# A change to a kernel

A Trainium2 kernel in raw Bass. Each change is traced through the code before it is run; then its result is given, and at the end why.

## The inputs

From the reference program:

~~~python
kernel_name = 'mk_recurrent_d2_jaxref_r8_50f9f7'
~~~

The reference program's inputs, by name, type and shape:

~~~text
L0_attn_x: float32 [8, 256, 256]
L0_attn_W_qkv: float32 [256, 768]
L0_attn_W_o: float32 [256, 256]
L0_ffn_W1: float32 [1024, 256]
L0_ffn_W2: float32 [256, 1024]
L0_ffn_W3: float32 [1024, 256]
L1_attn_wq: float32 [2048, 256]
L1_attn_wk: float32 [2048, 256]
L1_attn_wv: float32 [2048, 256]
L1_attn_wo: float32 [256, 2048]
L1_attn_q_norm_w: float32 [128]
L1_attn_k_norm_w: float32 [128]
L1_attn_rope_cos: float32 [256, 64]
L1_attn_rope_sin: float32 [256, 64]
L1_ffn_gate_w: float32 [16, 256]
L1_ffn_gate_b: float32 [16]
L1_ffn_w1_shared: float32 [256, 176]
L1_ffn_w2_shared: float32 [176, 256]
L1_ffn_w3_shared: float32 [256, 176]
L1_ffn_w1_routed: float32 [16, 256, 176]
L1_ffn_w2_routed: float32 [16, 176, 256]
L1_ffn_w3_routed: float32 [16, 256, 176]
~~~

## The kernel

This version passes the check below. Parts that the changes do not touch are left out, as marked.

~~~python
import concourse.bass as bass
from concourse import mybir
from contextlib import ExitStack
F32 = mybir.dt.float32
F32R = mybir.dt.float32r
BF16 = mybir.dt.bfloat16
ALU = mybir.AluOpType
ACT = mybir.ActivationFunctionType
AX = mybir.AxisListType
P = 128
NB, T, D = 8, 256, 256
TT, KD = T // P, D // P
NT = NB * TT
H0, E0 = 16, 16
GH = 4
NG = H0 // GH
GR = GH * E0
KR = GR + 2
FF = 1024
NJ = FF // P
# ... lines 21 to 23 left out
NE, TOPK, HE = 16, 4, 176
# ... lines 25 to 28 left out
def build(nc, x, pack_qk, pack_vo, pack_w1, pack_w3, pack_w2, pack_attn, pack_moe, gate_b, q_norm, k_norm,
          rope_cosT, rope_sinT, ident_c, hadamard_c, tri_add_c, tri_mul_c, alibi_q_c, alibi_k_c, head_mask_c, before_c, out):
    ctx = ExitStack()
    with ctx:
        def sem(name):
            return ctx.enter_context(nc.semaphore(name))
# ... lines 35 to 39 left out
        xs_all = sb("x_all", [P, NT, D])
        probT = sb("probT", [P, NB * T], F32R)
        ident = sb("ident", [P, P])
        raw = sb("raw", [P, 2, 2048])
        qk_scale = sb("qk_scale", [P, H1])
        tri_mul = sb("tri_mul", [P, P])
        half_pow = sb("half_pow", [P, 8])
        a_stack = ExitStack()
        def sa(name, shape, dt=F32):
            return sb(name, shape, dt, a_stack)
        wqk_h, wqk_l = sa("wqk_h", [P, KD, NG * P], F32R), sa("wqk_l", [P, KD, NG * P], F32R)
        w1_h, w1_l = sa("w1_h", [P, KD, FF], F32R), sa("w1_l", [P, KD, FF], F32R)
# ... lines 52 to 67 stand in the diff
        pex = sa("pex", [P, 3, GH, P])
        pT0 = sa("pT0", [P, 3, GH, P])
        rden0 = sa("rden0", [P, NG, TT, GH])
        y0 = sa("y0", [P, TT, D])
        th0, hid = sa("th0", [P, 2, T]), sa("hid", [P, 2, T])
        hid_h, hid_l = sa("hid_h", [P, 4, T], F32R), sa("hid_l", [P, 4, T], F32R)
        wvo_h, wvo_l = sa("wvo_h", [P, 1280], F32R), sa("wvo_l", [P, 1280], F32R)
        gate_bias, before = sa("gate_bias", [P, NE]), sa("before", [P, NE, NE])
        st1, mv1, ve1, rs1 = sa("st1", [P, TT, 6]), sa("mv1", [P, TT, 2]), sa("ve1", [P, TT]), sa("rs1", [P, TT])
        waited = sa("waited", [P, 1])
        xn1 = sa("xn1", [P, TT, D])
        yT0h, yT0l = sa("yT0h", [P, KD, T], F32R), sa("yT0l", [P, KD, T], F32R)
        s0 = sa("s0", [P, TT, D])
        gate0 = sa("gate0", [P, TT, D])
        xT1h_c, xT1l_c = sa("xT1h_c", [P, KD, T], F32R), sa("xT1l_c", [P, KD, T], F32R)
        lgT = sa("lgT", [P, T])
        r_th, r_sc = sa("r_th", [P, TT, NE]), sa("r_sc", [P, TT, NE])
        r_gt, r_ge = sa("r_gt", [P, TT, NE, NE]), sa("r_ge", [P, TT, NE, NE])
        r_rank, r_w = sa("r_rank", [P, TT, NE]), sa("r_w", [P, TT, NE])
        r_sum, r_p = sa("r_sum", [P, TT]), sa("r_p", [P, TT, NE])
        r_split = sa("r_split", [P, TT, P], F32R)
# ... lines 89 to 115 left out
        x0_loaded, x_loaded, consts_loaded = sem("x0_loaded"), sem("x_loaded"), sem("consts_loaded")
        ident_loaded, w2_loaded = sem("ident_loaded"), sem("w2_loaded")
        raw_loaded = [sem("raw_loaded0"), sem("raw_loaded1")]
        out_stored = sem("out_stored")
        consts_made, rope_made, pow_made = sem("consts_made"), sem("rope_made"), sem("pow_made")
        wa_hi, wa_lo = sem("wa_hi"), sem("wa_lo")
        fw_step, fw_hi, fw_lo, fw_done, w2_hi, w2_lo = (sem(n) for n in (
            "fw_step", "fw_hi", "fw_lo", "fw_done", "w2_hi", "w2_lo"))
        xT0_ps, qk0_ps, v0_ps, s0_ps, pT0_ps, y0_ps, yT0_ps, o0_ps, up_ps, down_ps = (sem(n) for n in (
            "xT0_ps", "qk0_ps", "v0_ps", "s0_ps", "pT0_ps", "y0_ps", "yT0_ps", "o0_ps", "up_ps", "down_ps"))
        xT1_ps, lgT_ps, lg_ps, probT_ps = (sem(n) for n in ("xT1_ps", "lgT_ps", "lg_ps", "probT_ps"))
        xT0h_sb, v0_sb, exp0, pT0_sb, yT0h_sb, s0_sb, th0_sb, hidh_sb = (sem(n) for n in (
# ... lines 128 to 135 stand in the diff
        xT0l_sb, xT1l_sb, max0, z0_sb, hid_sb, hidl_sb = (sem(n) for n in (
            "xT0l_sb", "xT1l_sb", "max0", "z0_sb", "hid_sb", "hidl_sb"))
        rden0_sb, y0_sb, yT0l_sb, gf_sb, sgf_sb, x1_sb, route, split_sb = (sem(n) for n in (
            "rden0_sb", "y0_sb", "yT0l_sb", "gf_sb", "sgf_sb", "x1_sb", "route", "split_sb"))
        split_hi = sem("split_hi")
        qk1_ps, v1_ps, qT1_ps, kT1_ps, s1_ps, y1_ps, yT1_ps, o1_ps = (sem(n) for n in (
            "qk1_ps", "v1_ps", "qT1_ps", "kT1_ps", "s1_ps", "y1_ps", "yT1_ps", "o1_ps"))
        xs_sb, sq_sb, v1_sb, qT1_sb, tanh1, exp1, yT1h_sb, bw_hi = (sem(n) for n in (
            "xs_sb", "sq_sb", "v1_sb", "qT1_sb", "tanh1", "exp1", "yT1h_sb", "bw_hi"))
        ssq_sb, msq_sb, rstd_sb, qn_sb, masked1 = (sem(n) for n in ("ssq_sb", "msq_sb", "rstd_sb", "qn_sb", "masked1"))
        kT1_sb, rden1_sb, y1_sb, yT1l_sb, acc1, bw_lo, v1_ones = (sem(n) for n in (
            "kT1_sb", "rden1_sb", "y1_sb", "yT1l_sb", "acc1", "bw_lo", "v1_ones"))
        up1_ps, gate_ps, prob_ps, down1_ps, gT_ps = (sem(n) for n in ("up1_ps", "gate_ps", "prob_ps", "down1_ps", "gT_ps"))
        h3_sb, u_sb, th1_sb, wu_sb, z1_sb, z1h_sb, z1l_sb, acc_sb = (sem(n) for n in (
            "h3_sb", "u_sb", "th1_sb", "wu_sb", "z1_sb", "z1h_sb", "z1l_sb", "acc_sb"))
        cw_hi, cw_lo, rows_made, tho_sb, go_sb, so_sb, o_sb_made = (sem(n) for n in (
            "cw_hi", "cw_lo", "rows_made", "tho_sb", "go_sb", "so_sb", "o_sb_made"))
        N_CONST = 12
        def after(eng, s, value):
            if isinstance(value, int) and value <= 0:
                return
            eng.wait_ge(s, value)
        A_LOADS, C_PAIRS = 4, NC // 2
        def raw_ready(eng, n):
# ... lines 160 to 166 stand in the diff
        def _(sp):
            sp.dma_start(xs_all[:, 0:TT, :], x[0].rearrange("(t p) d -> p t d", p=P)).then_inc(x0_loaded, 16)
            sp.dma_start(ident[:], ident_c).then_inc(ident_loaded, 16)
            sp.dma_start(raw[:, 0, 0:KD * NG * P], pack_qk).then_inc(raw_loaded[0], 16)
            for dst, src in ((head_mask, head_mask_c), (tri_add32, tri_add_c),
                             (hadamard, hadamard_c), (tri_mul, tri_mul_c), (before, before_c)):
                sp.dma_start(dst[:], src).then_inc(consts_loaded, 16)
            sp.dma_start(alibi_q, alibi_q_c).then_inc(consts_loaded, 16)
            sp.dma_start(alibi_k, alibi_k_c).then_inc(consts_loaded, 16)
            sp.dma_start(gate_bias[:], gate_b.partition_broadcast(P)).then_inc(consts_loaded, 16)
            sp.dma_start(norm_w[:, 0:1], q_norm).then_inc(consts_loaded, 16)
            sp.dma_start(norm_w[:, 1:2], k_norm).then_inc(consts_loaded, 16)
# ... lines 179 to 198 left out
            def store_norm(b):
                sp.wait_ge(xT1l_sb, b + 1)
                for s, part in enumerate((xT1h_c, xT1l_c)):
                    sp.dma_start(xT1_dram[s, bass.ds(b, 1)].rearrange("a p n -> p (a n)"),
                                 part[:].bitcast(F32).rearrange("p k t -> p (k t)")).then_inc(xT1_stored, 16)
            def load_norm(b):
                sp.wait_ge(xT1_stored, 32 * (b + 1) if b == NB - 1 else 32 * (NB - 1))
                for s, part in enumerate((xT1h, xT1l)):
                    sp.dma_start(part[:, :, b * T:(b + 1) * T].bitcast(F32),
# ... lines 208 to 242 left out
        def _(pe):
# ... lines 244 to 251 left out
                o = banks[0][:, :].rearrange("p (k t) -> p k t", k=KD)
                for t in range(TT):
                    for k in range(KD):
                        last = pe.transpose(o[:, k, t * P:(t + 1) * P], xn0[:, t, k * P:(k + 1) * P], ident[:])
                last.then_inc(xT0_ps, 1)
            def up(b, j):
                n = UP_BANK[j]
                o = banks[n][:, :].rearrange("p (g t) -> p g t", g=2)
                for g, (wh, wl) in enumerate(((w1_h, w1_l), (w3_h, w3_l))):
                    for k in range(KD):
                        last = three(o[:, g, :], wh[:, k, j * P:(j + 1) * P], wl[:, k, j * P:(j + 1) * P],
# ... lines 263 to 268 stand in the diff
                for i, (qt, kt) in enumerate(((0, 0), (1, 0), (1, 1))):
                    o, c = trio[:, i, :], slice(qt * P, (qt + 1) * P)
                    q = [v[0:KR, g, c] for v in (qT0h, qT0l)]
                    k = [v[0:KR, g % 2, :, kt * P:(kt + 1) * P] for v in (kz0h, kz0l)]
                    if qt == kt:
                        pe.matmul(o, ident_b[:], tri_add[:].rearrange("p h k -> p (h k)"), start=True, stop=False)
                    o = o.rearrange("p (h k) -> p h k", h=GH)
                    pe.matmul(o, q[0], k[0], start=qt != kt, stop=False)
                    pe.matmul(o, q[0], k[1], start=False, stop=False)
                    last = pe.matmul(o, q[1], k[0], start=False, stop=True)
                last.then_inc(s0_ps, 1)
            def probs_T(b, g, blocks):
                pe.wait_ge(exp0, 4 * b + g + 1)
                for i in blocks:
                    n = 3 * g + i
                    after(pe, pT0_sb, 12 * b + n - 1)
                    o = more[:, n % 2, :].rearrange("p (h q) -> p h q", h=GH)
                    for h in range(GH):
                        last = pe.transpose(o[:, h, :], pex[:, i, h, :], ident[:])
                    last.then_inc(pT0_ps, 1)
            def mix(b, g):
# ... lines 290 to 293 left out
                o = banks[n][:, 0:TT * GH * (E0 + 1)].rearrange("p (t h e) -> p t h e", t=TT, h=GH)
                for h in range(GH):
                    hh = g * GH + h
# ... lines 297 to 300 left out
            def down(b, j):
                pe.wait_ge(hidl_sb, 8 * b + j + 1)
                o = more[:, 2, :].rearrange("p (t d) -> p t d", t=TT)
                for t in range(TT):
                    c = slice(t * P, (t + 1) * P)
# ... lines 306 to 308 left out
                    last = pe.matmul(o[:, t, :], hid_h[:, j % 4, c], w2_l[:, j, :], start=False, stop=j == NJ - 1,
                                     skip_group_check=True)
                last.then_inc(down_ps, 1)
            def norm_T1(b, n=0):
                pe.wait_ge(xn1_sb, 2 * b + 2)
                o = banks[n][:, :].rearrange("p (k t) -> p k t", k=KD)
                for t in range(TT):
                    for k in range(KD):
                        last = pe.transpose(o[:, k, t * P:(t + 1) * P], xn1[:, t, k * P:(k + 1) * P], ident[:])
                last.then_inc(xT1_ps, 1)
# ... lines 319 to 335 left out
            def out_T(b):
                pe.wait_ge(y0_sb, 4 * b + 4)
                o = banks[0][:, :].rearrange("p (k t) -> p k t", k=KD)
                for tt in range(TT):
                    for k in range(KD):
                        last = pe.transpose(o[:, k, tt * P:(tt + 1) * P], y0[:, tt, k * P:(k + 1) * P], ident[:])
                last.then_inc(yT0_ps, 1)
            def project_out(b):
# ... lines 344 to 346 left out
                for tt in range(TT):
                    for k in range(KD):
                        c = slice(tt * P, (tt + 1) * P)
# ... lines 350 to 353 left out
            def queries_keys(b, pair):
                o = banks[1][:, :].rearrange("p (g t) -> p g t", g=2)
                for n in range(2):
                    c = slice((2 * pair + n) * P, (2 * pair + n + 1) * P)
# ... lines 358 to 361 left out
            def values(b):
                o = banks[0][:, :].rearrange("p (t d) -> p t d", t=TT)
                wv = [w[:, 0:512].rearrange("p (k d) -> p k d", k=KD) for w in (wvo_h, wvo_l)]
                for tt in range(TT):
                    for k in range(KD):
                        c = slice(tt * P, (tt + 1) * P)
# ... lines 368 to 371 left out
            def batch(b, first, final):
# ... lines 373 to 379 left out
                pe.wait_ge(qT0l_sb, 2 * b + 1)
# ... lines 381 to 385 left out
                if first:
                    pe.wait_ge(consts_made, 1)
                    pe.wait_ge(alibi_lo, 2)
# ... lines 389 to 391 left out
                pe.wait_ge(qT0l_sb, 2 * b + 2)
# ... lines 393 to 402 left out
                if not first:
                    norm_T1(t)
                if first:
                    pe.wait_ge(fw_lo, 1)
                    pe.wait_ge(hid_sb, 4)
                    for i in range(4):
                        if i >= 2:
                            pe.wait_ge(w2_lo, i - 1)
                        c = slice(2 * i, 2 * i + 2)
                        o = banks[i % 2][:, :].rearrange("p (j d) -> p j d", j=2)
                        pe.matmul(o, hadamard_r[:], w2_h[:, c, :], start=True, stop=False)
                        pe.matmul(o, hadamard_r[:], w2_l[:, c, :], start=False, stop=True).then_inc(fw_done, 1)
# ... lines 415 to 474 left out
            def project_qk(n, i, tt):
                b, par = i % NB, (i // NB) % 2
                w = [v[:, par, 0:1024].rearrange("p (k c) -> p k c", k=KD) for v in (bw_h, bw_l)]
                c = slice(b * T + tt * P, b * T + (tt + 1) * P)
# ... lines 479 to 483 left out
            def project_v(n, i):
# ... lines 485 to 487 left out
                for tt in range(TT):
                    c = slice(b * T + tt * P, b * T + (tt + 1) * P)
# ... lines 490 to 538 left out
            def project_o(n, i):
# ... lines 540 to 543 left out
                for tt in range(TT):
                    c = slice(tt * P, (tt + 1) * P)
# ... lines 546 to 550 left out
            def unit_pair(w, first):
                for i in range(2 * NB):
# ... lines 553 to 581 left out
                    if first and i == 0:
                        norm_T1(t, 1)
# ... lines 584 to 617 left out
            def hidden_up(m, i):
                par, blk, c, r = (i // 8) % 2, (i % 8) // 2, i % 2, i % 2
                cols = slice(blk * BLK, (blk + 1) * BLK)
                for s, o, read, done in ((0, b1[r], u_sb, up1_ps), (1, b3[r], h3_sb, gate_ps)):
# ... lines 622 to 627 left out
                    last.then_inc(done, 1)
# ... lines 629 to 633 left out
            def hidden_down(m, i):
# ... lines 635 to 639 left out
                for k in range(KD):
                    d = slice(k * P, (k + 1) * P)
# ... lines 642 to 670 left out
                o = banks[n % 2][:, :].rearrange("p (t d) -> p t d", t=TT)
                for t in range(TT):
                    c = (n % 2) * T + t * P
                    for k in range(KD):
                        last = pe.transpose(o[:, t, k * P:(k + 1) * P], g_o[:, k, c:c + P], ident[:])
                last.then_inc(gT_ps, 1)
        @block.scalar
        def _(act):
            raw_ready(act, 0)
            act.activation(wqk_h[:].rearrange("p k c -> p (k c)"), raw[:, 0, 0:KD * NG * P], ACT.Copy).then_inc(wa_hi, 1)
            def norm_T0(b):
                act.wait_ge(xT0_ps, b + 1)
# ... lines 683 to 699 stand in the diff
                    for h in range(GH):
                        c = slice(h * P, (h + 1) * P)
                        if t == 0:
                            o, i = pex[:, 0, h, :], trio[:, 0, c]
                        else:
                            o, i = pex[:, 1:3, h, :], trio[:, 1:3, c]
                        last = act.activation(o, i, ACT.Exp, bias=nmax[:, g, t, h:h + 1])
                last.then_inc(exp0, 1)
            def probs_T(b, g, blocks):
                after(act, y0_ps, 4 * b + g)
                for i in blocks:
                    n = 3 * g + i
                    act.wait_ge(pT0_ps, 12 * b + n + 1)
                    act.activation(pT0[:, i, :, :].rearrange("p h q -> p (h q)"), more[:, n % 2, :], ACT.Copy)\
# ... lines 714 to 719 left out
            def hidden_hi(b, j):
                act.wait_ge(hid_sb, 8 * b + j + 1)
                after(act, down_ps, 8 * b + j - 3)
                act.activation(hid_h[:, j % 4, :], hid[:, j % 2, :], ACT.Copy).then_inc(hidh_sb, 1)
# ... lines 724 to 728 left out
            def norm_T1(b, n=0):
                act.wait_ge(xT1_ps, b + 1)
                after(act, xT1_stored, 32 * b)
                after(act, lgT_ps, b)
                act.activation(xT1h_c[:].rearrange("p k t -> p (k t)"), banks[n][:, :], ACT.Copy).then_inc(xT1h_sb, 1)
            def logits_T(b, n=0):
                act.wait_ge(lgT_ps, b + 1)
                act.activation(lgT[:], banks[n][:, 0:T], ACT.Copy).then_inc(lgT_sb, 1)
# ... lines 737 to 740 left out
            def route_T(b, n=0):
                act.wait_ge(probT_ps, b + 1)
                act.activation(probT[:, bass.ds(b * T, T)], banks[n][:, 0:T], ACT.Copy).then_inc(probT_sb, 1)
            def project_out(b):
                act.wait_ge(o0_ps, b + 1)
                after(act, x1_sb, b)
                act.activation(s0[:].rearrange("p t d -> p (t d)"), banks[0][:, :], ACT.Copy).then_inc(s0_sb, 1)
            def ffn_hi(n, w):
                raw_ready(act, n)
                act.activation(w[:].rearrange("p k c -> p (k c)"), raw[:, n % 2, :], ACT.Copy).then_inc(wa_hi, 1)
            def batch(b, first, final):
                t = b - 1
                if not first:
                    gate_out(t)
# ... lines 755 to 765 stand in the diff
                               ACT.Copy).then_inc(v0_sb, 1)
                if first:
                    ffn_hi(3, w3_h)
                gate_tanh(b, 0)
# ... lines 770 to 789 stand in the diff
                        act.wait_ge(fw_done, i + 1)
                        act.activation(w2_h[:, 2 * i:2 * i + 2, :].rearrange("p j d -> p (j d)"), banks[i % 2][:, :],
                                       ACT.Copy, scale=0.5 * float(FF) ** -0.5).then_inc(w2_hi, 1)
                gate_tanh(b, 4)
                if not first:
                    logits_T(t)
                hidden_hi(b, 4)
                probs_T(b, 1, (0, 1))
                gate_tanh(b, 5)
                probs_T(b, 1, (2,))
                exps(b, 2)
# ... lines 801 to 817 left out
                act.activation(yT0h[:].rearrange("p k t -> p (k t)"), banks[0][:, :], ACT.Copy).then_inc(yT0h_sb, 1)
            norm_T0(0)
            act.wait_ge(consts_loaded, 16 * N_CONST)
            act.activation(qT0h[GR:KR, :, :].rearrange("p g t -> p (g t)"), alibi_q, ACT.Copy)\
               .then_inc(alibi_hi, 1)
            act.activation(kz0h[GR:KR, :, :, :].rearrange("p g h t -> p (g h t)"),
                           alibi_k, ACT.Copy).then_inc(alibi_hi, 1)
            raw_ready(act, 1)
            act.activation(wvo_h[:], raw[:, 1, 0:1280], ACT.Copy).then_inc(wa_hi, 1)
# ... lines 827 to 832 left out
            def unit_hi(v, par, q):
# ... lines 834 to 837 left out
                c = slice(512 * q, 512 * q + 512)
                act.activation(bw_h[:, par, c], raw[:, raw_half, c], ACT.Copy).then_inc(bw_hi, 1)
# ... lines 840 to 849 left out
            def step(n, i, first, last_unit, next_unit):
                def live(lag):
                    return not first or i >= lag
                for tt in range(TT):
# ... lines 854 to 856 left out
                    act.activation(xs[:, i % 2, tt, :, :, :].rearrange("p s h e -> p (s h e)"), banks[tt][:, :],
                                   ACT.Copy).then_inc(xs_sb, 1)
# ... lines 859 to 863 left out
                act.activation(v1[:, i % 4, :, :, 0:E1], banks[0][:, :].rearrange("p (t h e) -> p t h e", t=TT, h=2),
                               ACT.Copy).then_inc(v1_sb, 1)
                if first and i == 0:
                    norm_T1(t, 1)
# ... lines 868 to 880 left out
            def key_query(n, i):
                act.wait_ge(qT1_ps, n + 1)
                act.activation(qT1[:, i % 2, :, :].rearrange("p h t -> p (h t)"), trio[:, 2, :], ACT.Copy)\
# ... lines 884 to 888 left out
            def out_hi(n, i):
                act.wait_ge(yT1_ps, n + 1)
                after(act, o1_ps, n - 1)
                act.activation(yT1h[:, i % 2, :, :].rearrange("p h t -> p (h t)"), trio[:, 2, :], ACT.Copy)\
# ... lines 893 to 909 left out
            def pair_hi(p, par, q):
# ... lines 911 to 914 left out
                c = slice(512 * q, 512 * q + 512)
                act.activation(cw_h[:, par, c], raw[:, raw_half, c], ACT.Copy).then_inc(cw_hi, 1)
            def pair_rows(p, par):
                act.activation(rows_cur[:, par, :, :].rearrange("p c h -> p (c h)"),
                               raw[:, (A_LOADS + NU + par) % 2, 1536:1536 + 2 * P], ACT.Copy).then_inc(rows_made, 1)
            def expert_step(m, i, shared):
# ... lines 921 to 923 left out
                act.activation(h3[:, r, :], trio[:, r, :], ACT.Copy).then_inc(h3_sb, 1)
# ... lines 925 to 932 left out
                act.activation(z1h[:, r, :], z1[:, r, :], ACT.Copy).then_inc(z1h_sb, 1)
# ... lines 934 to 954 left out
        def _(dve):
# ... lines 956 to 959 left out
            def f32(ap):
                return ap.bitcast(F32)
            def lo(out, full, hi):
                return dve.tensor_tensor(out=out, in0=full, in1=f32(hi), op=ALU.subtract)
# ... lines 964 to 982 left out
            def normalise(b, xn, mv, rs, rs_sem, xn_sem):
                dve.wait_ge(rs_sem, b + 1)
                for t in range(TT):
                    dve.tensor_scalar(out=xn[:, t, :], in0=tile(b, t), scalar1=mv[:, t, 0:1], scalar2=rs[:, t:t + 1],
                                      op0=ALU.subtract, op1=ALU.mult).then_inc(xn_sem, 1)
            stats(0, st0, mv0, ve0, st0_sb, mv0_sb, ve0_sb)
            normalise(0, xn0, mv0, rs0, rs0_sb, xn0_sb)
            raw_ready(dve, 0)
            dve.wait_ge(wa_hi, 1)
            lo(wqk_l[:].rearrange("p k c -> p (k c)"), raw[:, 0, 0:KD * NG * P], wqk_h[:].rearrange("p k c -> p (k c)"))\
                .then_inc(wa_lo, 1)
            def norm_T0(b):
# ... lines 995 to 1009 stand in the diff
                   qT0h[0:GR, 2 * pair:2 * pair + 2, :].rearrange("p g t -> p (g t)")).then_inc(qT0l_sb, 1)
            def maxima(b, g):
                dve.wait_ge(s0_ps, 4 * b + g + 1)
                dve.tensor_reduce(out=nmax[:, g, 0, :], in_=trio[:, 0, :].rearrange("p (h k) -> p h k", h=GH),
                                  axis=AX.X, op=ALU.max, negate=True).then_inc(max0, 1)
                dve.tensor_reduce(out=nmax[:, g, 1, :], in_=trio[:, 1:3, :].rearrange("p c (h k) -> p h c k", h=GH),
                                  axis=AX.XY, op=ALU.max, negate=True).then_inc(max0, 1)
            def hidden(b, j):
                n = UP_BANK[j]
                r = j % 2
                dve.wait_ge(th0_sb, 8 * b + j + 1)
                dve.scalar_tensor_tensor(out=th0[:, r, :], in0=th0[:, r, :], scalar=1.0, in1=banks[n][:, 0:T],
                                         op0=ALU.add, op1=ALU.mult).then_inc(z0_sb, 1)
                dve.wait_ge(z0_sb, 8 * b + j + 1)
                after(dve, hidl_sb, 8 * b + j - 1)
                dve.tensor_tensor(out=hid[:, r, :], in0=banks[n][:, T:2 * T], in1=th0[:, r, :], op=ALU.mult)\
                   .then_inc(hid_sb, 1)
            def heads_out(b, g):
                n = MIX_BANK[g]
                dve.wait_ge(y0_ps, 4 * b + g + 1)
                o = banks[n][:, 0:TT * GH * (E0 + 1)].rearrange("p (t h e) -> p t h e", t=TT, h=GH)
                dve.reciprocal(out=rden0[:, g, :, :], in_=o[:, :, :, E0]).then_inc(rden0_sb, 1)
                dve.wait_ge(rden0_sb, 4 * b + g + 1)
                y = y0[:, :, g * GH * E0:(g + 1) * GH * E0].rearrange("p t (h e) -> p t h e", h=GH)
                dve.tensor_tensor(out=y, in0=o[:, :, :, 0:E0],
                                  in1=rden0[:, g, :, :].unsqueeze(3).to_broadcast([P, TT, GH, E0]), op=ALU.mult)\
                   .then_inc(y0_sb, 1)
            def gate_out(b):
                dve.wait_ge(thf_sb, b + 1)
                flat = gate0[:].rearrange("p t d -> p (t d)")
                dve.scalar_tensor_tensor(out=flat, in0=flat, scalar=1.0, in1=more[:, 2, :], op0=ALU.add, op1=ALU.mult)\
                   .then_inc(gf_sb, 1)
            def gate_s(b):
                dve.wait_ge(gf_sb, b + 1)
                dve.wait_ge(s0_sb, b + 1)
                dve.tensor_tensor(out=gate0[:], in0=gate0[:], in1=s0[:], op=ALU.mult).then_inc(sgf_sb, 1)
            def residual(b):
                dve.wait_ge(sgf_sb, b + 1)
                dve.scalar_tensor_tensor(out=seq(b), in0=gate0[:], scalar=0.5, in1=seq(b), op0=ALU.mult, op1=ALU.add)\
                   .then_inc(x1_sb, 1)
            def norm_T1(b, n=0):
                dve.wait_ge(xT1h_sb, b + 1)
                lo(xT1l_c[:].rearrange("p k t -> p (k t)"), banks[n][:, :], xT1h_c[:].rearrange("p k t -> p (k t)"))\
                    .then_inc(xT1l_sb, 1)
            def router(b):
# ... lines 1055 to 1061 left out
                link(dve.scalar_tensor_tensor(out=r_sc[:], in0=r_th[:], scalar=0.5,
                                              in1=gate_bias[:].unsqueeze(1).to_broadcast([P, TT, NE]),
                                              op0=ALU.mult, op1=ALU.add))
                other, own = r_sc[:].unsqueeze(2).to_broadcast(four), r_sc[:].unsqueeze(3).to_broadcast(four)
                link(dve.tensor_tensor(out=r_ge[:], in0=other, in1=own, op=ALU.is_ge))
                link(dve.tensor_tensor(out=r_ge[:], in0=r_ge[:], in1=before[:].unsqueeze(1).to_broadcast(four),
                                       op=ALU.mult))
# ... lines 1069 to 1071 left out
                link(dve.scalar_tensor_tensor(out=r_w[:], in0=r_rank[:], scalar=float(TOPK), in1=r_sc[:],
                                              op0=ALU.is_lt, op1=ALU.mult))
                link(dve.tensor_reduce(out=r_sum[:], in_=r_w[:], axis=AX.X, op=ALU.add))
                link(dve.reciprocal(out=r_sum[:], in_=r_sum[:]))
                link(dve.tensor_tensor(out=r_p[:], in0=r_w[:], in1=r_sum[:].unsqueeze(2).to_broadcast([P, TT, NE]),
                                       op=ALU.mult))
# ... lines 1078 to 1080 left out
                lo(r_split[:, :, NE:2 * NE], r_p[:], r_split[:, :, 0:NE]).then_inc(split_sb, 1)
            def butterfly(k):
# ... lines 1083 to 1089 left out
                dve.tensor_tensor(out=o[:, :, k % 2, :], in0=i[:, :, 0, :], in1=i[:, :, 1, :],
                                  op=(ALU.add, ALU.subtract)[k % 2]).then_inc(fw_step, 1)
            def hadamard_lo():
                dve.wait_ge(fw_hi, 1)
                lo(w2_l[:].rearrange("p j d -> p (j d)"), raw[:, 1, :], w2_h[:].rearrange("p j d -> p (j d)"))\
                    .then_inc(fw_lo, 1)
                for i in range(4):
                    dve.wait_ge(w2_hi, i + 1)
                    c = slice(2 * i, 2 * i + 2)
                    dve.scalar_tensor_tensor(out=w2_l[:, c, :].rearrange("p j d -> p (j d)"), in0=banks[i % 2][:, :],
                                             scalar=0.5 * float(FF) ** -0.5,
                                             in1=f32(w2_h[:, c, :]).rearrange("p j d -> p (j d)"),
                                             op0=ALU.mult, op1=ALU.subtract).then_inc(w2_lo, 1)
            def batch(b, first, final):
                t = b - 1
                def beside(*steps):
                    for k in steps if first else ():
                        butterfly(k)
                def ffn_lo(n, wl, wh):
                    dve.wait_ge(wa_hi, n + 1)
# ... lines 1110 to 1123 stand in the diff
                if not first:
                    gate_s(t)
                beside(0)
                hidden(b, 0)
                if not first:
# ... lines 1129 to 1135 stand in the diff
                hidden(b, 2)
                beside(3, 4)
                if not first:
                    normalise(t, xn1, mv1, rs1, rs1_sb, xn1_sb)
                maxima(b, 1)
                beside(5)
# ... lines 1142 to 1148 stand in the diff
                hidden(b, 4)
                maxima(b, 2)
                if not final:
                    stats(b + 1, st0, mv0, ve0, st0_sb, mv0_sb, ve0_sb)
                hidden(b, 5)
                heads_out(b, 1)
                if not first:
                    router(t)
                maxima(b, 3)
                hidden(b, 6)
                heads_out(b, 2)
                if not final:
# ... lines 1161 to 1166 left out
                lo(yT0l[:].rearrange("p k t -> p (k t)"), banks[0][:, :], yT0h[:].rearrange("p k t -> p (k t)"))\
# ... lines 1168 to 1171 left out
            lo(wvo_l[:], raw[:, 1, 0:1280], wvo_h[:]).then_inc(wa_lo, 1)
            dve.wait_ge(alibi_hi, 2)
            lo(qT0l[GR:KR, :, :].rearrange("p g t -> p (g t)"), alibi_q,
               qT0h[GR:KR, :, :].rearrange("p g t -> p (g t)")).then_inc(alibi_lo, 1)
            lo(kz0l[GR:KR, :, :, :].rearrange("p g h t -> p (g h t)"),
               alibi_k,
               kz0h[GR:KR, :, :, :].rearrange("p g h t -> p (g h t)")).then_inc(alibi_lo, 1)
            dve.wait_ge(consts_loaded, 16 * N_CONST)
            dve.tensor_copy(ident_b[:], ident[:])
            dve.tensor_copy(tri_add[:], tri_add32[:].unsqueeze(1).to_broadcast([P, GH, P]))
            dve.tensor_copy(hadamard_r[:], hadamard[:])
# ... lines 1183 to 1190 left out
            def unit_lo(v, par, q):
                half = (A_LOADS + par) % 2
                dve.wait_ge(bw_hi, 4 * v + q + 1)
                c = slice(512 * q, 512 * q + 512)
                lo(bw_l[:, par, c], raw[:, half, c], bw_h[:, par, c]).then_inc(bw_lo, 1)
            def squares(n, i, tt):
                dve.wait_ge(xs_sb, 2 * n + tt + 1)
                x_qk = xs[:, i % 2, tt, :, :, :].rearrange("p s h e -> p (s h e)")
                dve.tensor_tensor(out=sq[:, tt, :], in0=x_qk, in1=x_qk, op=ALU.mult).then_inc(sq_sb, 1)
# ... lines 1200 to 1202 left out
            def mean_squares(n, i):
                dve.wait_ge(ssq_sb, 2 * n + 2)
                dve.tensor_scalar(out=msq[:, i % 2, :], in0=ssq[:, i % 2, :, :].rearrange("p t h -> p (t h)"),
                                  scalar1=1.0 / E1, scalar2=RMS_EPS, op0=ALU.mult, op1=ALU.add).then_inc(msq_sb, 1)
            def key_T(n, i, unit):
                dve.wait_ge(kT1_ps, n + 1)
                dve.tensor_tensor(out=kT1[:, i % 2, :, :], in0=more[:, 2, :].rearrange("p (h t) -> p h t", h=2),
                                  in1=qk_scale[:, bass.ds(2 * unit, 2)].unsqueeze(2).to_broadcast([P, 2, T]),
                                  op=ALU.mult).then_inc(kT1_sb, 1)
            def heads_out1(n, i):
# ... lines 1213 to 1216 left out
                dve.tensor_tensor(out=y1[:, i % 2, :, :, :], in0=o[:, :, :, 0:E1],
                                  in1=rden1[:, i % 2, :, :].unsqueeze(3).to_broadcast([P, TT, 2, E1]), op=ALU.mult)\
# ... lines 1219 to 1228 left out
            def out_lo(n, i):
                dve.wait_ge(yT1h_sb, n + 1)
                lo(yT1l[:, i % 2, :, :].rearrange("p h t -> p (h t)"), trio[:, 2, :],
                   yT1h[:, i % 2, :, :].rearrange("p h t -> p (h t)")).then_inc(yT1l_sb, 1)
            def unit_pair(w, first, final):
                for i in range(2 * NB):
# ... lines 1235 to 1240 left out
                    if first and i == 0:
                        norm_T1(t, 1)
# ... lines 1243 to 1275 left out
            def pair_lo(p, par, q):
                half = (A_LOADS + NU + par) % 2
                dve.wait_ge(cw_hi, 3 * p + q + 1)
                c = slice(512 * q, 512 * q + 512)
                lo(cw_l[:, par, c], raw[:, half, c], cw_h[:, par, c]).then_inc(cw_lo, 1)
# ... lines 1281 to 1290 left out
            def four_chunks(w, first, final):
                for i in range(16):
                    m, r = 16 * w + i, i % 2
                    shared = final and i >= 8
                    if shared:
                        dve.wait_ge(th1_sb, m + 1)
                        dve.scalar_tensor_tensor(out=u[:, r, :], in0=th1[:, r, :], scalar=1.0, in1=banks[r][:, :],
                                                 op0=ALU.add, op1=ALU.mult).then_inc(u_sb, 1)
                    else:
                        dve.wait_ge(up1_ps, m + 1)
                        dve.wait_ge(h3_sb, m + 1)
                        dve.tensor_tensor(out=u[:, r, :], in0=banks[r][:, :], in1=h3[:, r, :], op=ALU.mult)\
# ... lines 1303 to 1306 left out
                        dve.tensor_tensor(out=w_u[:, r, :], in0=prob, in1=u[:, r, :], op=ALU.mult).then_inc(wu_sb, 1)
# ... lines 1308 to 1310 left out
                    if shared:
                        dve.wait_ge(u_sb, m + 1)
                        dve.wait_ge(h3_sb, m + 1)
                        dve.tensor_tensor(out=z1[:, r, :], in0=u[:, r, :], in1=h3[:, r, :], op=ALU.mult)\
                           .then_inc(z1_sb, 1)
                    else:
                        dve.wait_ge(wu_sb, m + 1)
                        dve.wait_ge(th1_sb, m + 1)
                        dve.scalar_tensor_tensor(out=z1[:, r, :], in0=th1[:, r, :], scalar=1.0, in1=w_u[:, r, :],
                                                 op0=ALU.add, op1=ALU.mult).then_inc(z1_sb, 1)
# ... lines 1321 to 1329 left out
            for n in range(NBLK):
                dve.wait_ge(tho_sb, n + 1)
                after(dve, gT_ps, 2 * n)
                dve.scalar_tensor_tensor(out=g_o[:], in0=th_o[:], scalar=1.0, in1=acc[:, :, n * BLK:(n + 1) * BLK],
                                         op0=ALU.add, op1=ALU.mult).then_inc(go_sb, 1)
                for b in (2 * n, 2 * n + 1):
                    dve.wait_ge(gT_ps, b + 1)
                    s = s_acc[:, 2 * b:2 * b + 2, :].rearrange("p t d -> p (t d)")
                    dve.tensor_tensor(out=s, in0=banks[b % 2][:, :], in1=s, op=ALU.mult).then_inc(so_sb, 1)
                    dve.wait_ge(so_sb, b + 1)
                    xb = xs_all[:, 2 * b:2 * b + 2, :].rearrange("p t d -> p (t d)")
                    dve.scalar_tensor_tensor(out=xb, in0=s, scalar=0.25, in1=xb, op0=ALU.mult, op1=ALU.add)\
                       .then_inc(o_sb_made, 1)
        @block.gpsimd
        def _(pool):
            pool.memset(half_pow[:], -0.5).then_inc(pow_made, 1)
            pool.memset(v0[:, :, :, E0:E0 + 1], 1.0).then_inc(pow_made, 1)
            pool.memset(r_split[:].bitcast(F32).rearrange("p t e -> p (t e)"), 0.0).then_inc(pow_made, 1)
            def inverse_root(b, ve, rs, ve_sem, rs_sem):
                pool.wait_ge(ve_sem, b + 1)
                pool.tensor_tensor(out=rs[:], in0=ve[:], in1=half_pow[:, 0:TT], op=ALU.pow).then_inc(rs_sem, 1)
# ... lines 1351 to 1361 stand in the diff
                pool.tensor_tensor(out=hid_l[:, j % 4, :], in0=hid[:, j % 2, :], in1=hid_h[:, j % 4, :].bitcast(F32),
                                   op=ALU.subtract).then_inc(hidl_sb, 1)
            def batch(b, first, final):
# ... lines 1365 to 1371 stand in the diff
                    inverse_root(t, ve1, rs1, ve1_sb, rs1_sb)
# ... lines 1373 to 1381 stand in the diff
                for j in range(5, NJ):
                    hidden_lo(b, j)
            batch(0, True, False)
            col = [norm_w[:, s:s + 1].to_broadcast([P, H1]) for s in range(2)]
            pool.tensor_tensor(out=cosT_sb[:], in0=cosT_sb[:], in1=cosT_sb[:], op=ALU.mult).then_inc(rope_made, 1)
            pool.tensor_tensor(out=sinT_sb[:], in0=sinT_sb[:], in1=sinT_sb[:], op=ALU.mult).then_inc(rope_made, 1)
            pool.wait_ge(rope_made, 2)
            pool.tensor_tensor(out=cosT_sb[:], in0=cosT_sb[:], in1=sinT_sb[:], op=ALU.add).then_inc(rope_made, 1)
            pool.wait_ge(rope_made, 3)
            pool.tensor_tensor(out=cosT_sb[:], in0=cosT_sb[:], in1=col[0], op=ALU.mult).then_inc(rope_made, 1)
            pool.wait_ge(rope_made, 4)
            pool.tensor_tensor(out=cosT_sb[:], in0=cosT_sb[:], in1=col[1], op=ALU.mult).then_inc(rope_made, 1)
            pool.wait_ge(rope_made, 5)
            pool.tensor_scalar(out=qk_scale[:], in0=cosT_sb[:], scalar1=float(E1) ** -0.5 / CAP, scalar2=0.0,
                               op0=ALU.mult, op1=ALU.add).then_inc(rope_made, 1)
# ... lines 1397 to 1402 left out
            def norm_q(n, i):
# ... lines 1404 to 1407 left out
                for tt in range(TT):
                    last = pool.tensor_tensor(out=qn[:, r, tt, :, :], in0=xs[:, r, tt, 0, :, :],
                                              in1=rstd[:, r, 4 * tt:4 * tt + 2].unsqueeze(2).to_broadcast([P, 2, E1]),
                                              op=ALU.mult)
                last.then_inc(qn_sb, 1)
            def mask(n, i):
                pool.wait_ge(exp1, n + 1)
                p = pT1[:, i % 2, :, :].rearrange("p h (c t) -> p h c t", c=3)[:, :, ::2, :]
                pool.tensor_tensor(out=p, in0=p, in1=tri_mul[:].unsqueeze(1).unsqueeze(1).to_broadcast([P, 2, 2, P]),
                                   op=ALU.mult).then_inc(masked1, 1)
# ... lines 1418 to 1429 left out
            def four_chunks(w):
                for i in range(16):
                    m, r = 16 * w + i, i % 2
                    pool.wait_ge(z1h_sb, m + 1)
                    pool.tensor_tensor(out=z1l[:, r, :], in0=z1[:, r, :], in1=z1h[:, r, :].bitcast(F32),
                                       op=ALU.subtract).then_inc(z1l_sb, 1)
            with pool.Fori(0, NC // 4) as w:
                four_chunks(w)
def _layouts(x, W_qkv, W_o, W1, W2, W3, wq, wk, wv, wo, gate_w, w1s, w2s, w3s, w1r, w2r, w3r):
# ... lines 1439 to 1442 left out
    qk = chunks(W_qkv[:, :2 * D].reshape(D, 2, NG, GR).transpose(0, 2, 1, 3).reshape(D, 2 * D)).reshape(P, -1)
# ... lines 1444 to 1447 left out
    for n in range(NU):
        r = slice(2 * E1 * n, 2 * E1 * (n + 1))
# ... lines 1450 to 1465 left out
    for n in range(NC // 2):
        c = slice(2 * P * n, 2 * P * (n + 1))
# ... lines 1468 to 1477 left out
def _constants():
# ... lines 1479 to 1481 left out
    hadamard = np.array([[1.0]])
    while hadamard.shape[0] < P:
        hadamard = np.block([[hadamard, hadamard], [hadamard, -hadamard]])
    slopes = f(2.0) ** (f(-8.0) / np.arange(1, H0 + 1, dtype=f))
    alibi_q, alibi_k = np.zeros((2, NG, T), f), np.zeros((2, 2, GH, T), f)
    for g in range(NG):
        alibi_q[g // 2, g] = 1
        alibi_k[g // 2, g % 2] = slopes[g * GH:(g + 1) * GH, None] * np.arange(T, dtype=f)
    head_mask = np.zeros((P, GH), f)
    for h in range(GH):
        head_mask[h * E0:(h + 1) * E0, h] = f(E0) ** f(-0.5)
    before = np.broadcast_to((np.arange(NE)[None, :] < np.arange(NE)[:, None]), (P, NE, NE))
    return dict(ident_c=np.eye(P, dtype=f), hadamard_c=hadamard.astype(f),
                tri_add_c=np.where(r[None, :] <= r[:, None], 0.0, -1e30).astype(f),
                tri_mul_c=(r[:, None] <= r[None, :]).astype(f), alibi_q_c=alibi_q.reshape(2, -1),
                alibi_k_c=alibi_k.reshape(2, -1), head_mask_c=head_mask,
                before_c=np.ascontiguousarray(before, f))
# ... lines 1499 to 1518 left out
~~~

## The check

Each version is built for the chip and then run in the instruction-level simulator with its race detector on. The run must end, and the outputs must be finite and agree with the reference within bounds. A version can fail by a data race, a semaphore race, a deadlock, NaN or inf, wrong values, a read of memory that it has not written, or a refusal by the build. The simulator fills memory that was never written with NaN and refuses most reads of bytes that still belong to an earlier tile.

## Change 1, to the kernel above

~~~diff
--- before.py
+++ after.py
@@ -52,16 +52,16 @@
         w3_h, w3_l = sa("w3_h", [P, KD, FF], F32R), sa("w3_l", [P, KD, FF], F32R)
         w2_h, w2_l = sa("w2_h", [P, NJ, D], F32R), sa("w2_l", [P, NJ, D], F32R)
         w2_a = sa("w2_a", [P, NJ * D])
-        hadamard, hadamard_r = sa("hadamard", [P, P]), sa("hadamard_r", [P, P], F32R)
+        hadamard_r = sa("hadamard_r", [P, P], F32R)
         ident_b, tri_add = sa("ident_b", [P, P], BF16), sa("tri_add", [P, GH, P], BF16)
-        tri_add32 = sa("tri_add32", [P, P])
         head_mask = sa("head_mask", [P, GH])
         cosT_sb, sinT_sb, norm_w = sa("cosT_sb", [P, H1]), sa("sinT_sb", [P, H1]), sa("norm_w", [P, 2])
         st0, mv0, ve0, rs0 = sa("st0", [P, TT, 6]), sa("mv0", [P, TT, 2]), sa("ve0", [P, TT]), sa("rs0", [P, TT])
         xn0 = sa("xn0", [P, TT, D])
         xT0h, xT0l = sa("xT0h", [P, KD, T], F32R), sa("xT0l", [P, KD, T], F32R)
         qT0h, qT0l = sa("qT0h", [P, NG, T], F32R), sa("qT0l", [P, NG, T], F32R)
-        kT0, kz0 = sa("kT0", [P, 2, T]), sa("kz0", [P, GH, T])
+        kT0 = sa("kT0", [P, 2, T])
+        kT0h, kT0l = sa("kT0h", [P, NG, T], F32R), sa("kT0l", [P, NG, T], F32R)
         kz0h, kz0l = sa("kz0h", [P, 2, GH, T], F32R), sa("kz0l", [P, 2, GH, T], F32R)
         v0 = sa("v0", [P, TT, H0, E0 + 1])
         nmax = sa("nmax", [P, NG, 2, GH])
@@ -128,8 +128,8 @@
             "xT0h_sb", "v0_sb", "exp0", "pT0_sb", "yT0h_sb", "s0_sb", "th0_sb", "hidh_sb"))
         thf_sb, xT1h_sb, lgT_sb, rth_sb, probT_sb = (sem(n) for n in (
             "thf_sb", "xT1h_sb", "lgT_sb", "rth_sb", "probT_sb"))
-        kT0_sb, qT0h_sb, qT0l_sb, kz0_sb, kz0h_sb, kz0l_sb, alibi_hi, alibi_lo, xT1_stored = (sem(n) for n in (
-            "kT0_sb", "qT0h_sb", "qT0l_sb", "kz0_sb", "kz0h_sb", "kz0l_sb", "alibi_hi", "alibi_lo", "xT1_stored"))
+        kT0_sb, kT0h_sb, kT0l_sb, qT0h_sb, qT0l_sb, kz0h_sb, kz0l_sb, alibi_hi, alibi_lo, xT1_stored = (sem(n) for n in (
+            "kT0_sb", "kT0h_sb", "kT0l_sb", "qT0h_sb", "qT0l_sb", "kz0h_sb", "kz0l_sb", "alibi_hi", "alibi_lo", "xT1_stored"))
         xT1_loaded = [sem(f"xT1_loaded{b}") for b in range(NB)]
         st0_sb, mv0_sb, ve0_sb, rs0_sb, xn0_sb = (sem(n) for n in ("st0_sb", "mv0_sb", "ve0_sb", "rs0_sb", "xn0_sb"))
         st1_sb, mv1_sb, ve1_sb, rs1_sb, xn1_sb = (sem(n) for n in ("st1_sb", "mv1_sb", "ve1_sb", "rs1_sb", "xn1_sb"))
@@ -160,7 +160,8 @@
             eng.wait_ge(raw_loaded[n % 2], 16 * (n // 2 + 1))
         UP_BANK = (1, 0, 1, 1, 1, 1, 0, 1)
         MIX_BANK = (0, 0, 1, 1)
-        alibi_q = kz0[GR:KR, :, :].rearrange("p h t -> p (h t)")
+        hadamard, tri_add32 = y0[:, 0, 0:P], y0[:, 0, P:2 * P]
+        alibi_q = pex[GR:KR, 0:2, :, :].rearrange("p c h t -> p (c h t)")
         alibi_k = xs_all[GR:KR, NT // 2:NT, :].rearrange("p t d -> p (t d)")
         block = ctx.enter_context(nc.Block())
         @block.sync
@@ -263,6 +264,8 @@
                                      xT0h[:, k, :], xT0l[:, k, :], k == 0, k == KD - 1)
                 last.then_inc(up_ps, 1)
             def scores(b, g):
+                if g == 0:
+                    pe.wait_ge(kz0h_sb, b + 1)
                 pe.wait_ge(kz0l_sb, 4 * b + g + 1)
                 pe.wait_ge(qT0l_sb, 2 * b + g // 2 + 1)
                 after(pe, exp0, 4 * b + g)
@@ -683,17 +686,14 @@
                 act.activation(xT0h[:].rearrange("p k t -> p (k t)"), banks[0][:, :], ACT.Copy).then_inc(xT0h_sb, 1)
             def queries_keys(b, pair):
                 act.wait_ge(qk0_ps, 2 * b + pair + 1)
-                after(act, kz0_sb, 4 * b + 2 * pair)
+                after(act, kT0l_sb, 2 * b + pair)
                 act.activation(kT0[0:GR, :, :].rearrange("p g t -> p (g t)"), banks[1][GR:2 * GR, :], ACT.Copy)\
                    .then_inc(kT0_sb, 1)
                 after(act, s0_ps, 4 * (b - 1) + 2 * pair + 2)
                 act.activation(qT0h[0:GR, 2 * pair:2 * pair + 2, :].rearrange("p g t -> p (g t)"),
                                banks[1][0:GR, :], ACT.Copy).then_inc(qT0h_sb, 1)
-            def head_keys(b, g):
-                act.wait_ge(kz0_sb, 4 * b + g + 1)
-                after(act, s0_ps, 4 * b + g - 1)
-                act.activation(kz0h[0:GR, g % 2, :, :].rearrange("p h t -> p (h t)"),
-                               kz0[0:GR, :, :].rearrange("p h t -> p (h t)"), ACT.Copy).then_inc(kz0h_sb, 1)
+                act.wait_ge(kT0_sb, 2 * b + pair + 1)
+                act.activation(kT0h[0:GR, 2 * pair:2 * pair + 2, :], kT0[0:GR, :, :], ACT.Copy).then_inc(kT0h_sb, 1)
             def exps(b, g):
                 act.wait_ge(max0, 8 * b + 2 * g + 2)
                 for t in range(TT):
@@ -755,11 +755,9 @@
                 queries_keys(b, 0)
                 if not first:
                     project_out(t)
-                head_keys(b, 0)
                 queries_keys(b, 1)
                 if first:
                     ffn_hi(2, w1_h)
-                head_keys(b, 1)
                 act.wait_ge(v0_ps, b + 1)
                 after(act, y0_ps, 4 * b)
                 act.activation(v0[:, :, :, 0:E0], banks[0][:, :].rearrange("p (t h e) -> p t h e", t=TT, h=H0),
@@ -770,20 +768,18 @@
                 exps(b, 0)
                 gate_tanh(b, 1)
                 hidden_hi(b, 0)
-                head_keys(b, 2)
                 hidden_hi(b, 1)
                 gate_tanh(b, 2)
                 probs_T(b, 0, (0, 1))
                 gate_tanh(b, 3)
                 probs_T(b, 0, (2,))
+                if not first:
+                    norm_T1(t)
                 exps(b, 1)
-                if not first:
-                    norm_T1(t)
                 if first:
                     act.wait_ge(fw_step, 6)
                     act.activation(w2_h[:].rearrange("p j d -> p (j d)"), raw[:, 1, :], ACT.Copy).then_inc(fw_hi, 1)
                 hidden_hi(b, 2)
-                head_keys(b, 3)
                 hidden_hi(b, 3)
                 if first:
                     for i in range(4):
@@ -995,15 +991,16 @@
                 dve.wait_ge(xT0h_sb, b + 1)
                 lo(xT0l[:].rearrange("p k t -> p (k t)"), banks[0][:, :], xT0h[:].rearrange("p k t -> p (k t)"))\
                     .then_inc(xT0l_sb, 1)
-            def head_keys(b, g):
-                dve.wait_ge(kT0_sb, 2 * b + g // 2 + 1)
-                after(dve, kz0l_sb, 4 * b + g)
-                dve.tensor_tensor(out=kz0[0:GR, :, :], in0=kT0[0:GR, g % 2, :].unsqueeze(1).to_broadcast([GR, GH, T]),
+            def keys_lo(b, pair):
+                dve.wait_ge(kT0h_sb, 2 * b + pair + 1)
+                c = slice(2 * pair, 2 * pair + 2)
+                lo(kT0l[0:GR, c, :], kT0[0:GR, :, :], kT0h[0:GR, c, :]).then_inc(kT0l_sb, 1)
+            def first_head_keys(b):
+                dve.wait_ge(kT0h_sb, 2 * b + 1)
+                after(dve, s0_ps, 4 * b - 1)
+                dve.tensor_tensor(out=kz0h[0:GR, 0, :, :], in0=f32(kT0h[0:GR, 0, :]).unsqueeze(1).to_broadcast([GR, GH, T]),
                                   in1=head_mask[0:GR, :].unsqueeze(2).to_broadcast([GR, GH, T]), op=ALU.mult)\
-                   .then_inc(kz0_sb, 1)
-            def head_keys_lo(b, g):
-                dve.wait_ge(kz0h_sb, 4 * b + g + 1)
-                lo(kz0l[0:GR, g % 2, :, :], kz0[0:GR, :, :], kz0h[0:GR, g % 2, :, :]).then_inc(kz0l_sb, 1)
+                   .then_inc(kz0h_sb, 1)
             def queries_lo(b, pair):
                 dve.wait_ge(qT0h_sb, 2 * b + pair + 1)
                 lo(qT0l[0:GR, 2 * pair:2 * pair + 2, :].rearrange("p g t -> p (g t)"), banks[1][0:GR, :],
@@ -1110,14 +1107,14 @@
                     lo(wl[:].rearrange("p k c -> p (k c)"), raw[:, n % 2, :], wh[:].rearrange("p k c -> p (k c)"))\
                         .then_inc(wa_lo, 1)
                 queries_lo(b, 0)
-                head_keys(b, 0)
-                head_keys_lo(b, 0)
+                keys_lo(b, 0)
+                first_head_keys(b)
                 if not first:
                     gate_out(t)
-                head_keys(b, 1)
                 if first:
                     ffn_lo(2, w1_l, w1_h)
                 queries_lo(b, 1)
+                keys_lo(b, 1)
                 if first:
                     ffn_lo(3, w3_l, w3_h)
                 maxima(b, 0)
@@ -1129,7 +1126,6 @@
                     residual(t)
                 beside(1)
                 hidden(b, 1)
-                head_keys(b, 2)
                 beside(2)
                 if not first:
                     stats(t, st1, mv1, ve1, st1_sb, mv1_sb, ve1_sb, b)
@@ -1142,7 +1138,6 @@
                 hidden(b, 3)
                 if not first:
                     norm_T1(t)
-                head_keys(b, 3)
                 if first:
                     hadamard_lo()
                 heads_out(b, 0)
@@ -1351,11 +1346,15 @@
             pool.wait_ge(pow_made, 3)
             inverse_root(0, ve0, rs0, ve0_sb, rs0_sb)
             pool.wait_ge(consts_loaded, 16 * N_CONST)
-            def head_keys_lo(b, g, before):
-                pool.wait_ge(kz0h_sb, 4 * b + g + 1)
+            def head_keys(b, g, parts, before):
+                pool.wait_ge(kT0l_sb, 2 * b + g // 2 + 1)
+                after(pool, s0_ps, 4 * b + g - 1)
                 after(pool, hidl_sb, before)
-                pool.tensor_tensor(out=kz0l[0:GR, g % 2, :, :], in0=kz0[0:GR, :, :],
-                                   in1=kz0h[0:GR, g % 2, :, :].bitcast(F32), op=ALU.subtract).then_inc(kz0l_sb, 1)
+                for out, k in parts:
+                    last = pool.tensor_tensor(out=out[0:GR, g % 2, :, :],
+                                              in0=k[0:GR, g, :].bitcast(F32).unsqueeze(1).to_broadcast([GR, GH, T]),
+                                              in1=head_mask[0:GR, :].unsqueeze(2).to_broadcast([GR, GH, T]), op=ALU.mult)
+                last.then_inc(kz0l_sb, 1)
                 pool.wait_ge(kz0l_sb, 4 * b + g + 1)
             def hidden_lo(b, j):
                 pool.wait_ge(hidh_sb, 8 * b + j + 1)
@@ -1365,7 +1364,9 @@
                 t = b - 1
                 if not first:
                     pool.wait_ge(rs0_sb, b + 1)
-                head_keys_lo(b, 1, NJ * b)
+                hi_part, lo_part = (kz0h, kT0h), (kz0l, kT0l)
+                head_keys(b, 0, (lo_part,), NJ * b)
+                head_keys(b, 1, (hi_part, lo_part), NJ * b)
                 hidden_lo(b, 0)
                 hidden_lo(b, 1)
                 if not first:
@@ -1373,9 +1374,9 @@
                 hidden_lo(b, 2)
                 if not first:
                     pool.wait_ge(rs1_sb, b)
-                head_keys_lo(b, 2, NJ * b + 3)
-                head_keys_lo(b, 3, NJ * b + 3)
+                head_keys(b, 2, (hi_part, lo_part), NJ * b + 3)
                 hidden_lo(b, 3)
+                head_keys(b, 3, (hi_part, lo_part), NJ * b + 4)
                 hidden_lo(b, 4)
                 if not final:
                     inverse_root(b + 1, ve0, rs0, ve0_sb, rs0_sb)
~~~

### Trace

1. The hunks in order.
 - Allocation: `hadamard`, `tri_add32` and `kz0` go; `kT0h`, `kT0l` ([P, NG, T], F32R) come.
 - Semaphores: `kz0_sb` goes; `kT0h_sb`, `kT0l_sb` come.
 - Aliases: `hadamard`/`tri_add32` lie on `y0[:, 0, :]`, `alibi_q` on `pex[GR:KR, 0:2]`.
 - PE `scores`: a `kz0h_sb` wait for g = 0.
 - ACT `queries_keys`: new `kT0l_sb` wait and `kT0h` copy; `head_keys` is gone.
 - ACT `batch`: four `head_keys` calls go; `norm_T1(t)` moves ahead of `exps(b, 1)`.
 - DVE: `keys_lo` and `first_head_keys` replace `head_keys`/`head_keys_lo`; calls rearranged.
 - Pool: `head_keys` does the mask multiply for lo (g = 0) or hi and lo (g = 1..3); head 3 moves after `hidden_lo(b, 3)`.

2. Space. Removed: 512 + 512 + 4096 B. Added: 2 × 4096 B. Net +3072 B per partition. Printed persistent tensors: 16384 + 8192 + 512 + 16384 + 512 + 32 = 42016, plus `qk_scale`. Phase-A tensors: weights and `w2_a` 65536; `hadamard_r` to `norm_w` about 1944 (taking H1 as 16); st0 group 80; xn0 2048; xT0 4096; qT0 8192; kT0 2048; kT0h/l 8192; kz0h/l 16384; v0 2176; nmax 128; pex and pT0 12288; rden0 128; y0 2048; th0/hid 4096; hid_h/l 8192; wvo 10240; gate_bias and before 1088; st1 group and waited 84; xn1 2048; yT0 4096; s0 and gate0 4096; xT1 4096; lgT 1024; router tensors 5768. That sums to 170116, so about 212196 in all. The Trainium skill gives about 208 KiB usable on trn2, 212992 B. Some hundreds of bytes remain. H1 is a left-out constant, as are any allocations on lines 35–39 and 89–115, so the total is not certain; nothing printed exceeds the limit.

3. Alias on `y0`. Does a write reach it before its last read? The DMAs count in `consts_loaded`; DVE waits `16 * N_CONST`, then copies into `tri_add` and `hadamard_r`. The first `y0` writer is `heads_out(0, 0)`, later on the same DVE queue and behind `y0_ps`, which PE reaches only after `consts_made`. The slice is 2 × 128 of 256 columns, shape [P, P]. No overlap in time.

4. Alias on `pex`. 2·4·128 = 1024 = NG·T, so the shape matches. Readers are the ACT copy to `qT0h[GR:KR]` and the DVE `lo` to `qT0l[GR:KR]`, both inputs starting at partition 64. The first overwrite is `exps(0, 0)`, waiting `max0` ≥ 2. `maxima` needs `s0_ps` ≥ 1, and PE executes `pe.wait_ge(alibi_lo, 2)` in the first batch. Even if the unprinted place of `scores(0, 0)` were doubted, both `maxima` and the alibi `lo` are on DVE, which is strict FIFO, the alibi one first.

5. `kT0` reuse. Pair n = 2b + pair waits `kT0l_sb` ≥ n, so all n earlier `keys_lo` reads are over; each of those followed the ACT copy via `kT0h_sb`. The ACT read-after-write is covered by `act.wait_ge(kT0_sb, 2 * b + pair + 1)`. First trip: 0, skipped. Pair 1 of b = 0 waits 1, supplied by `keys_lo(0, 0)`, whose waits are met by ACT's first pair. No cycle.

6. `kT0h`/`kT0l` overwritten too soon? In batch b+1, pair 0, ACT has waited `s0_ps` ≥ 4b + 2 before `qT0h`, and the `kT0h` write follows on that queue. `scores(b, 1)` waited `kz0l_sb` ≥ 4b + 2, so Pool has finished g = 0 and 1; `scores(b, 0)` waited `kz0h_sb` ≥ b + 1, covering the DVE reader. Pair 1 needs 4b + 4, covering g = 2 and 3. `keys_lo` of the next batch waits that `kT0h_sb`, so `kT0l` inherits the order.

7. `kz0h`/`kz0l` slots g % 2. g = 0: DVE and Pool both wait `s0_ps` ≥ 4b − 1, scores(b−1, 2), the last slot-0 reader. g = 1: ≥ 4b, scores(b−1, 3). g = 2: ≥ 4b + 1, scores(b, 0); this also orders Pool's hi write after DVE's `first_head_keys`. g = 3: ≥ 4b + 2. At b = 0 the values −1, 0, 1, 2 give two skips.

8. Only the lo multiply carries the increment; is hi complete too? The Trainium skill states GpSimd is strict FIFO per Q7 core, and completion needs all eight cores' writes drained. Both multiplies cover the same partitions 0–63, so each core does hi first. `head_mask` is covered by Pool's own `consts_loaded` wait; `kT0h` reaches Pool through `kT0l_sb`. `kz0l_sb` now has Pool alone as incrementer, `kz0h_sb` DVE alone, so no wait has rival increments.

9. Values. The mask is 16^-0.5 = 0.25 or 0; a power of two commutes with the F32R rounding, so hi·0.25 and lo·0.25 equal the old split. Alibi rows 64–65 of both slots are still written separately. Operands are SBUF, all starting at partition 0.

10. Deadlock by `norm_T1(t)` ahead of `exps(b, 1)`? ACT needs `xT1_ps`, PE needs `xn1_sb`; DVE issues `normalise(t)` before `maxima(b, 1)`, after `hidden(b, 2)`, which needs only `gate_tanh(b, 2)`, earlier on ACT. PE's lines 393–402 ahead of its `norm_T1` are left out. Could `scores(b, 2)`, needing `exp0` ≥ 4b + 2, sit there? In the passing order it required `kz0l_sb` 4b + 3, hence `hidl_sb` 8b + 3, hence `hidden_hi(b, 2)`, which followed ACT `norm_T1`; it would have hung already. A `probs_T(b, 1, (0, 1))` there would also have hung: block n = 4 waits on ACT's copy of n = 3, later than `norm_T1`. `mix(b, 0)` uses bank 0 and DVE reads it after `norm_T1`, without needing `exps(b, 1)`.

11. Pool head 3 after `hidden_lo(b, 3)`: this needs `hidden_hi(b, 3)`, then `scores(b, 3)`. That scores already waits `exp0` ≥ 4b + 3, and `exps(b, 2)` follows `hidden_hi(b, 4)` on ACT. No new cycle. Head 2's `hidl_sb` 8b + 3 is supplied by Pool's three earlier calls; the inverse root feeding `normalise` precedes `hidden_lo(b, 2)`.

12. Waits removed with the old blocks. ACT's `kz0_sb` wait once implied DVE `gate_out(t)` had read `more[:, 2]`; `down(b, 0)` waits `hidl_sb` ≥ 8b + 1, descended from `hidden(b, 0)`, after `gate_out` on DVE. `pex` reuse by `exps(b, 1)` follows ACT's wait on `pT0_ps` 12b + 3. Both survive.

13. No fault stands. The riskiest new accesses are Pool's hi writes into `kz0h`, closed by `after(pool, s0_ps, 4 * b + g - 1)`. What doubt remains is the narrow SBUF margin and the unprinted PE lines. The forecast is a pass.

Verdict before the run: it passes the check (chance of passing: 84 in 100).

### Result

The version passed the check.

## Why change 1 passed

A near version failed with a semaphore race:

~~~text
SemaphoreRace: Pool (I-10113) increments semaphore 151:kz0h_sb from 1 to 2 and is not ordered after PE (I-274)'s wait for it >= 1, which can be met by DVE (I-7591) (incremented it to 1) and also by this update: on hardware the wait may pass after either.
~~~

From that version to this one:

~~~diff
--- before.py
+++ after.py
@@ -265,5 +265,6 @@
                 last.then_inc(up_ps, 1)
             def scores(b, g):
-                pe.wait_ge(kz0h_sb, 4 * b + g + 1)
+                if g == 0:
+                    pe.wait_ge(kz0h_sb, b + 1)
                 pe.wait_ge(kz0l_sb, 4 * b + g + 1)
                 pe.wait_ge(qT0l_sb, 2 * b + g // 2 + 1)
@@ -1350,10 +1351,9 @@
                 after(pool, s0_ps, 4 * b + g - 1)
                 after(pool, hidl_sb, before)
-                for part, k, done in (("hi", kT0h, kz0h_sb), ("lo", kT0l, kz0l_sb)):
-                    if part in parts:
-                        pool.tensor_tensor(out=(kz0h if part == "hi" else kz0l)[0:GR, g % 2, :, :],
-                                           in0=k[0:GR, g, :].bitcast(F32).unsqueeze(1).to_broadcast([GR, GH, T]),
-                                           in1=head_mask[0:GR, :].unsqueeze(2).to_broadcast([GR, GH, T]), op=ALU.mult)\
-                            .then_inc(done, 1)
+                for out, k in parts:
+                    last = pool.tensor_tensor(out=out[0:GR, g % 2, :, :],
+                                              in0=k[0:GR, g, :].bitcast(F32).unsqueeze(1).to_broadcast([GR, GH, T]),
+                                              in1=head_mask[0:GR, :].unsqueeze(2).to_broadcast([GR, GH, T]), op=ALU.mult)
+                last.then_inc(kz0l_sb, 1)
                 pool.wait_ge(kz0l_sb, 4 * b + g + 1)
             def hidden_lo(b, j):
@@ -1365,6 +1365,7 @@
                 if not first:
                     pool.wait_ge(rs0_sb, b + 1)
-                head_keys(b, 0, ("lo",), NJ * b)
-                head_keys(b, 1, ("hi", "lo"), NJ * b)
+                hi_part, lo_part = (kz0h, kT0h), (kz0l, kT0l)
+                head_keys(b, 0, (lo_part,), NJ * b)
+                head_keys(b, 1, (hi_part, lo_part), NJ * b)
                 hidden_lo(b, 0)
                 hidden_lo(b, 1)
@@ -1374,7 +1375,7 @@
                 if not first:
                     pool.wait_ge(rs1_sb, b)
-                head_keys(b, 2, ("hi", "lo"), NJ * b + 3)
+                head_keys(b, 2, (hi_part, lo_part), NJ * b + 3)
                 hidden_lo(b, 3)
-                head_keys(b, 3, ("hi", "lo"), NJ * b + 4)
+                head_keys(b, 3, (hi_part, lo_part), NJ * b + 4)
                 hidden_lo(b, 4)
                 if not final:
~~~

The easiest place to break was the count that tells PE that `kz0h` is ready, because the high parts now have two writers: DVE's `first_head_keys` for g = 0 and Pool's `head_keys` for g = 1 to 3.

In the near version Pool also incremented `kz0h_sb`, while PE waited for `4 * b + g + 1`. The message names PE's wait for >= 1, met by DVE (I-7591) and also by Pool (I-10113). The Pool instruction is likely the first batch's g = 1 high multiply. Its waits do not order it after DVE's: `kT0l_sb` >= 1 comes from `keys_lo`, which DVE issues before `first_head_keys`, and `after(pool, s0_ps, 4 * b + g - 1)` is skipped at 0. PE could therefore have read slot 0 before DVE wrote it.

Here `kz0h_sb` has DVE as its sole incrementer, and PE waits for it at g = 0 with `b + 1`. Pool signals both parts with `last.then_inc(kz0l_sb, 1)`. The rule that an increment which a wait did not count must be ordered after that wait, or after the increments that it counted, fits the message.

The single increment also vouches for the high multiply. Both multiplies cover partitions 0 to 63, so each Q7 core does the high one first. The Trainium skill's GPSIMD page makes completion mean that the writes have landed.

On a chip. No chip run of this version is shown, and a pass in the simulator leaves that open.

The trace in hindsight. The forecast was right. Step 8 decided it: "no wait has rival increments", with `kz0h_sb` on DVE alone and `kz0l_sb` on Pool alone.

Step 10 is false twice.
- "needs only `gate_tanh(b, 2)`": `hidden(b, 2)` also waits for `hidl_sb` 8b + 1, which Pool's `hidden_lo(b, 0)` supplies, so no harm follows.
- "block n = 4 waits on ACT's copy of n = 3": `after(pe, pT0_sb, 12 * b + n - 1)` gives 12b + 3, the copy of n = 2, made before `norm_T1`.

So PE's `probs_T(b, 1, (0, 1))` ahead of its `norm_T1` would not have hung before; under the new order its `exp0` wait of 4b + 2 would. The lines that decide this are left out. The pass settles that, and the space total step 2 left open.

To carry over. When a change splits the writers of one buffer between two engines, check that every increment which a wait does not count is ordered after that wait or after the increments that it counts, or give each engine its own semaphore. Where one increment vouches for two Pool writes, check that it is on the later one in queue order.
